# A change to a kernel

A Trainium2 kernel in raw Bass. Each change is traced through the code before it is run; then its result is given, and at the end why.

## The inputs

The reference program's inputs, by name, type and shape:

~~~text
x: float32 [64, 64, 128]
ctx_1024: float32 [64, 64, 128]
mask_Bx1xSxS2_ik1: int32 [64, 1, 64, 64]
L0_xattn_Wq: float32 [128, 1024]
L0_xattn_bq: float32 [1024]
L0_xattn_Wk: float32 [128, 1024]
L0_xattn_bk: float32 [1024]
L0_xattn_Wv: float32 [128, 1024]
L0_xattn_bv: float32 [1024]
L0_xattn_Wu: float32 [1024, 128]
L0_xattn_bu: float32 [128]
L0_ffn_Wq: float32 [16, 8, 128]
L0_ffn_bq: float32 [16, 8]
L0_ffn_Wk: float32 [16, 8, 128]
L0_ffn_bk: float32 [16, 8]
L0_ffn_Wv: float32 [16, 8, 128]
L0_ffn_bv: float32 [16, 8]
L0_ffn_We: float32 [8, 128, 128]
L0_ffn_be: float32 [8, 128]
L0_ffn_Wsw: float32 [8, 128]
L0_ffn_bsw: float32 [8]
L0_ffn_gamma: float32 [128]
L0_ffn_beta: float32 [128]
L1_xattn_Wv: float32 [128, 128]
L1_xattn_bv: float32 [128]
L1_xattn_Wk: float32 [128, 128]
L1_xattn_bk: float32 [128]
L1_xattn_Wq: float32 [128, 128]
L1_xattn_bq: float32 [128]
L1_xattn_Wo: float32 [128, 128]
L1_xattn_bo: float32 [128]
L1_ffn_W_gate: float32 [128, 8]
L1_ffn_W_in: float32 [8, 128, 512]
L1_ffn_b_in: float32 [8, 512]
L1_ffn_W_out: float32 [8, 512, 128]
L1_ffn_b_out: float32 [8, 128]
~~~

## The kernel

This version passes the check below. Parts that the changes do not touch are left out, as marked.

~~~python
from contextlib import ExitStack
import concourse.bass as bass
from concourse import mybir
F32 = mybir.dt.float32
BF16 = mybir.dt.bfloat16
I32 = mybir.dt.int32
U32 = mybir.dt.uint32
ALU = mybir.AluOpType
ACT = mybir.ActivationFunctionType
AX = mybir.AxisListType
P = 128
BATCHES, SEQ, D = 64, 64, 128
TILES = BATCHES * SEQ // P
# ... lines 14 to 16 left out
PAIRS = CHUNKS // 2
# ... lines 18 to 20 left out
EXPERTS = 8
CAPACITY = int(1.2 * BATCHES * SEQ / EXPERTS)
MLP = 512
BLOCKS = MLP // P
EPS = 1e-5
TOP = 2
REGION = BATCHES * SEQ + P
SORTED = BATCHES * SEQ * TOP // P + EXPERTS
VCOL = 2 * HD + 1
# ... lines 30 to 32 left out
W_LOADS = 2 * EXPERTS + 2
BIAS_ROWS = EXPERTS * BLOCKS + EXPERTS
X_PARTS = 4
DMA = 16
class Tile:
    def __init__(self, group, at, count=TILES, size=2):
        self.group, self.at, self.count, self.size = group, at, count, size
        self.odd = at % 2
        self.index = group * size + at if at else group * size
    def back(self, lag):
        at = self.at - lag
        groups = at // self.size
        return Tile(self.group + groups if groups else self.group, at % self.size, self.count, self.size)
    @property
    def live(self):
        return not isinstance(self.group, int) or 0 <= self.index < self.count
def wait(eng, sem, value):
    if not isinstance(value, int) or value > 0:
        eng.wait_ge(sem, value)
def apart(eng):
    eng.nop(nofuse=True)
def over_tiles(eng, step, lag, count=TILES, size=2, before_loop=None):
    first = (lag + 2 * size - 1) // size
    for s in range(first * size):
        step(Tile(s // size, s % size, count, size))
    if before_loop:
        before_loop()
    with eng.Fori(first, count // size) as group:
        for at in range(size):
            step(Tile(group, at, count, size))
    for s in range(count, count + lag):
        step(Tile(s // size, s % size, count, size))
class Memory:
# ... lines 66 to 72 left out
    def sb(self, name, shape, dt=F32):
        return self.ctx.enter_context(self.nc.sbuf_tensor(f"{self.tag}_{name}", shape, dt))
    def ps(self, name, shape, dt=F32):
        return self.ctx.enter_context(self.nc.psum_tensor(f"{self.tag}_{name}_ps", shape, dt))
    def sem(self, name):
        self.semaphores.append(self.nc.alloc_semaphore(name=f"{self.tag}_{name}"))
        return self.semaphores[-1]
# ... lines 80 to 84 left out
def wide_attention(nc, dram, keep):
    ctx = ExitStack()
    with ctx:
        m = Memory(nc, ctx, "wide")
        x, ident, eps_pow = keep["x"], keep["ident"], keep["eps_pow"]
# ... lines 90 to 115 left out
        proj_ps = [m.ps(f"proj{i}", [P, 4, P]) for i in range(2)]
        score_ps = m.ps("score", [P, PER_TILE, CHUNKS * SEQ])
        turn_ps = m.ps("turn", [P, PER_TILE, 512])
        norm_ps = m.ps("norm", [P, 512])
        up_ps = m.ps("up", [P, 512])
# ... lines 121 to 159 left out
        def _(sp):
# ... lines 161 to 175 left out
            def step(t):
                u = t.back(-2)
# ... lines 178 to 180 left out
            with sp.Fori(0, TILES // 2 - 1) as group:
                step(Tile(group, 0))
                step(Tile(group, 1))
        @block.tensor
        def _(pe):
# ... lines 186 to 194 left out
            def turn_in(t):
                pe.wait_ge(xn_done, t.index + 1)
                pe.wait_ge(ctx_loaded[t.odd], (t.group + 1) * DMA)
                wait(pe, xc_done, t.index)
                pe.transpose(norm_ps[:, 0:P], xn[:, t.odd, :], ident[:, :])
                pe.transpose(norm_ps[:, P:2 * P], ctx_in[:, t.odd, :], ident[:, :]).then_inc(turned_in, 1)
# ... lines 201 to 233 left out
            def turn_prob(t):
                pe.wait_ge(prob_done, t.index + 1)
                wait(pe, out_t_done, t.index)
                for b in range(PER_TILE):
                    for c in range(PAIRS):
                        h = b * CHUNKS + 2 * c
                        last = pe.transpose(turn_ps[:, b, c * P:(c + 1) * P], prob[:, t.odd, h:h + 2, :], ident[:, :])
                last.then_inc(prob_turned, 1)
            def mix(t):
                pe.wait_ge(prob_t_done, t.index + 1)
                pe.wait_ge(v_done, 2 * t.index + 2)
                for b in range(PER_TILE):
                    for c in range(PAIRS):
                        for h in range(2):
                            at = (2 * c + h) * SEQ
                            last = pe.matmul(turn_ps[:, b, at:at + SEQ], v_block[:, t.odd, b, c, h, :, :],
# ... lines 250 to 259 left out
            def step(t):
                now, one, two, three = t, t.back(1), t.back(2), t.back(3)
                if two.live:
                    scores(two)
# ... lines 264 to 280 left out
            over_tiles(pe, step, 3)
        @block.scalar
        def _(act):
# ... lines 284 to 330 left out
            def step(t):
                now, one, two, three = t, t.back(1), t.back(2), t.back(3)
# ... lines 333 to 336 left out
                if two.live:
                    exponent(two)
# ... lines 339 to 346 left out
            over_tiles(act, step, 3)
        @block.vector
        def _(dve):
# ... lines 350 to 402 left out
            def step(t):
                now, one, two, three = t, t.back(1), t.back(2), t.back(3)
                if two.live:
                    shift(two)
# ... lines 407 to 410 left out
                if two.live:
                    totals(two)
# ... lines 413 to 420 left out
            over_tiles(dve, step, 3, before_loop=lambda: dve.wait_ge(x_rest, (X_PARTS - 1) * DMA))
        @block.gpsimd
        def _(pool):
# ... lines 424 to 438 left out
            def step(t):
                now, two = t, t.back(2)
                if now.live:
                    scale_root(now)
                if two.live:
                    divide(two)
                if now.live:
                    bias_x(now)
            over_tiles(pool, step, 2)
def start_weight_loads(sp, dram, keep):
    ffn, attn, loaded = keep["ffn"], keep["attn"], keep["weights_loaded"]
    for n, name in enumerate(("Wq", "Wk", "Wv")):
        sp.dma_start(ffn["w_in"][:, n, :], dram[f"L0_ffn_{name}"].rearrange("h e d -> (h e) d")).then_inc(loaded, DMA)
    sp.dma_start(ffn["w_in"][:, 3:, :], dram["L0_ffn_We"].rearrange("x e d -> e x d")).then_inc(loaded, DMA)
# ... lines 453 to 459 left out
    for n, name in enumerate(("Wq", "Wk", "Wv", "Wo")):
        sp.dma_start(attn["w_in"][:, n, :], dram[f"L1_xattn_{name}"]).then_inc(loaded, DMA)
# ... lines 462 to 465 left out
def start_later_loads(sp, dram, keep):
# ... lines 467 to 470 left out
    for n in range(EXPERTS):
        sp.dma_start(keep["w_in"][:, n, :], dram["L1_ffn_W_in"][n]).then_inc(keep["w_loaded"], DMA)
        sp.dma_start(keep["w_out"][:, n, :, :],
                     dram["L1_ffn_W_out"][n].rearrange("(c m) d -> m c d", m=P)).then_inc(keep["w_loaded"], DMA)
    sp.dma_start(keep["b_rows"][0:EXPERTS * BLOCKS, :],
                 dram["L1_ffn_b_in"].rearrange("x (c m) -> (x c) m", m=P)).then_inc(keep["w_loaded"], DMA)
    sp.dma_start(keep["b_rows"][EXPERTS * BLOCKS:, :], dram["L1_ffn_b_out"]).then_inc(keep["w_loaded"], DMA)
def routed_attention(nc, dram, keep):
    ctx = ExitStack()
    with ctx:
        m = Memory(nc, ctx, "rout")
        x, ident, eps_pow = keep["x"], keep["ident"], keep["eps_pow"]
        w_in, wsw_in, bq, bk, bv, gamma, beta, bsw, be = (
            keep["ffn"][n] for n in ("w_in", "wsw_in", "bq", "bk", "bv", "gamma", "beta", "bsw", "be"))
# ... lines 485 to 491 left out
        ones = m.sb("ones", [P, P], BF16)
# ... lines 493 to 510 left out
        hid = m.sb("hid", [P, 2, D])
        hid_t = m.sb("hid_t", [P, 2, P])
# ... lines 513 to 538 left out
        small_ps = m.ps("small", [P, 512])
        qkv_ps = m.ps("qkv", [P, 4, P])
        score_ps = m.ps("score", [P, PER_TILE, CHUNKS * SEQ])
        turn_ps = m.ps("turn", [P, PER_TILE, 512])
        exp_ps = m.ps("exp", [P, EXPERTS, D])
# ... lines 544 to 555 left out
        share_done, hid_raw_done, hid_done = m.sem("share_done"), m.sem("hid_raw_done"), m.sem("hid_done")
        hid_turned, hid_t_done, routed = m.sem("hid_turned"), m.sem("hid_t_done"), m.sem("routed")
# ... lines 558 to 564 left out
        y_done, z_pre_done, z_done = m.sem("y_done"), m.sem("z_pre_done"), m.sem("z_done")
# ... lines 566 to 574 left out
        def _(pe):
            pe.wait_ge(keep["weights_loaded"], LAYER_LOADS * DMA)
            for n in range(3):
                pe.transpose(small_ps[:, n * P:(n + 1) * P], w_in[:, n, :], ident[:, :])
            pe.transpose(small_ps[:, 3 * P:3 * P + EXPERTS], wsw_in[:, :], ident[0:EXPERTS, 0:EXPERTS]).then_inc(w_turned, 1)
            for n in range(EXPERTS):
                last = pe.transpose(exp_ps[:, n, :], w_in[:, 3 + n, :], ident[:, :])
# ... lines 582 to 595 left out
            def turn_prob(t):
                pe.wait_ge(exp_done, t.index + 1)
                wait(pe, hid_raw_done, t.index)
                for b in range(PER_TILE):
                    for c in range(PAIRS):
                        h = b * CHUNKS + 2 * c
                        last = pe.transpose(turn_ps[:, b, c * P:(c + 1) * P], expo[:, t.odd, h:h + 2, :], ident[:, :])
                last.then_inc(prob_turned, 1)
            def mix(t):
                pe.wait_ge(prob_t_done, t.index + 1)
                pe.wait_ge(v_done, t.index + 1)
                for b in range(PER_TILE):
                    for c in range(PAIRS):
                        at = (b * PAIRS + c) * 2 * VCOL
                        last = pe.matmul(turn_ps[:, 0, at:at + 2 * VCOL], prob_t[:, t.odd, b, c, :],
                                         v_block[:, t.odd, b, c, :, :], start=True, stop=True)
                last.then_inc(mixed, 1)
            def turn_hidden(t):
                pe.wait_ge(hid_done, t.index + 1)
                wait(pe, order_done, t.index)
                at = t.index + 4
                pe.wait_ge(e_t_done, min(at, TILES) if isinstance(at, int) else at)
                pe.transpose(small_ps[:, P:2 * P], hid[:, t.odd, :], ident[:, :]).then_inc(hid_turned, 1)
            def experts(t, half):
                part = slice(half * 4, half * 4 + 4)
                if half == 0:
                    wait(pe, be_step, 7) if isinstance(t.group, int) else None
                    pe.wait_ge(hid_t_done, t.index + 1)
                    at = t.index + 5
                    pe.wait_ge(e_t_done, min(at, TILES) if isinstance(at, int) else at)
                    pe.matmul(small_ps[:, 256:256 + EXPERTS], hid_t[:, t.odd, :], wsw_t[:, :], start=True,
                              stop=True).then_inc(routed, 1)
                    wait(pe, parts_done, t.index)
                pe.matmul(exp_ps[:, part, :], hid_t[:, t.odd, :], w_t[:, 3 + half * 4:7 + half * 4, :], start=True,
# ... lines 630 to 632 left out
            def count(t):
# ... lines 634 to 636 left out
                pe.matmul(small_ps[:, 264:264 + EXPERTS], ones[:, :], seen[:, :], start=False, stop=True).then_inc(counted, 1)
            def turn_in(t):
# ... lines 639 to 641 left out
                pe.transpose(small_ps[:, 0:P], e_now[:, t.odd, :], ident[:, :]).then_inc(e_turned, 1)
# ... lines 643 to 650 left out
            def step(t):
                now, one, two, three, four = t, t.back(1), t.back(2), t.back(3), t.back(4)
                if one.live:
                    project_qk(one)
                if two.live:
                    scores(two)
                if now.live:
                    turn_in(now)
                if four.live:
                    turn_hidden(four)
# ... lines 661 to 664 left out
                if four.live:
                    experts(four, 0)
                if three.live:
                    mix(three)
                if four.live:
                    experts(four, 1)
                    count(four)
            over_tiles(pe, step, 4)
        @block.scalar
        def _(act):
# ... lines 675 to 683 left out
            def bring_hidden(t):
                act.wait_ge(hid_turned, t.index + 1)
                wait(act, experts_done, 2 * t.index - 2)
                act.copy(hid_t[:, t.odd, :], small_ps[:, P:2 * P]).then_inc(hid_t_done, 1)
# ... lines 688 to 699 left out
            def weigh(t):
                act.wait_ge(weight_done, t.index + 1)
                act.wait_ge(experts_done, 2 * t.index + 2)
                wait(act, y_done, t.index)
# ... lines 704 to 724 left out
            def step(t):
                now, one, three, four, five = t, t.back(1), t.back(3), t.back(4), t.back(5)
# ... lines 727 to 732 left out
                if four.live:
                    bring_hidden(four)
# ... lines 735 to 738 left out
                if four.live:
                    route_exp(four)
                if one.live:
                    bring_v(one)
            over_tiles(act, step, 5)
        @block.vector
        def _(dve):
# ... lines 746 to 822 left out
            def take_hidden(t):
# ... lines 824 to 827 left out
                wait(dve, hid_done, t.index - 1)
# ... lines 829 to 835 left out
            def finish(t):
                dve.wait_ge(parts_done, t.index + 1)
                dve.tensor_reduce(y[:, :], parts[:, :, :].rearrange("p x f -> p f x"), AX.X, ALU.add).then_inc(y_done, 1)
                dve.wait_ge(y_done, t.index + 1)
                dve.wait_ge(pass_done, t.index + 1)
                dve.scalar_tensor_tensor(z_pre[:, :], hid[:, t.odd, :], pass_on[:, 0:1], y[:, :], ALU.mult,
# ... lines 842 to 858 left out
            def step(t):
                now, two, four, five, six = t, t.back(2), t.back(4), t.back(5), t.back(6)
# ... lines 861 to 864 left out
                if four.live:
                    take_hidden(four)
# ... lines 867 to 870 left out
                if two.live:
                    mask(two)
                if four.live:
                    route(four)
                if five.live:
                    finish(five)
                if isinstance(t.group, int) and t.index < 3:
                    split_expert_bias(t.index)
            over_tiles(dve, step, 6)
        @block.gpsimd
        def _(pool):
# ... lines 882 to 884 left out
            pool.memset(ones[:, :], 1.0).then_inc(masks_done, 1)
# ... lines 886 to 917 left out
            def bias_hidden(t):
                pool.wait_ge(hid_raw_done, t.index + 1)
                wait(pool, z_pre_done, t.index - 1)
                wait(pool, hid_turned, t.index - 1)
                pool.tensor_tensor(hid[:, t.odd, :], hid_raw[:, t.odd, :], bv[:, :], ALU.add).then_inc(hid_done, 1)
# ... lines 923 to 935 left out
            def step(t):
                now, one, two, four, five, six = t, t.back(1), t.back(2), t.back(4), t.back(5), t.back(6)
# ... lines 938 to 941 left out
                if four.live:
                    bias_hidden(four)
# ... lines 944 to 949 left out
                if two.live:
                    shift(two)
                if five.live:
                    scale_z_root(five)
            over_tiles(pool, step, 6)
def masked_attention(nc, dram, keep):
    ctx = ExitStack()
    with ctx:
        m = Memory(nc, ctx, "mask")
        x, ident, eps_pow = keep["x"], keep["ident"], keep["eps_pow"]
        w_in, bq, bk, bv, bo = (keep["attn"][n] for n in ("w_in", "bq", "bk", "bv", "bo"))
# ... lines 961 to 981 left out
        turn_in_ps = m.ps("turn_in", [P, 4, P])
        qk_ps = m.ps("qk", [P, 4, P])
        score_ps = m.ps("score", [P, PER_TILE, CHUNKS * SEQ])
        turn_ps = m.ps("turn", [P, PER_TILE, 512])
        v_ps = m.ps("v", [P, 512])
        mix_ps = m.ps("mix", [P, 512])
# ... lines 988 to 1006 left out
        def _(sp):
            sp.dma_start(ctx_in[:, 0, :], ctx_tiles[0]).then_inc(ctx_loaded[0], DMA)
            sp.dma_start(ctx_in[:, 1, :], ctx_tiles[1]).then_inc(ctx_loaded[1], DMA)
            def step(t):
                u = t.back(-2)
                sp.wait_ge(turned_in, t.index + 1)
                sp.dma_start(ctx_in[:, u.odd, :], ctx_tiles[u.index]).then_inc(ctx_loaded[u.odd], DMA)
            with sp.Fori(0, TILES // 2 - 1) as group:
                step(Tile(group, 0))
                step(Tile(group, 1))
        @block.tensor
        def _(pe):
            for n in range(4):
                last = pe.transpose(turn_in_ps[:, n, :], w_in[:, n, :], ident[:, :])
# ... lines 1021 to 1034 left out
            def turn_prob(t):
                pe.wait_ge(exp_done, t.index + 1)
                wait(pe, prob_t_done, t.index)
                for b in range(PER_TILE):
                    for c in range(PAIRS):
                        h = b * CHUNKS + 2 * c
                        last = pe.transpose(turn_ps[:, b, c * P:(c + 1) * P], expo[:, t.odd, h:h + 2, :], ident[:, :])
                last.then_inc(prob_turned, 1)
            def mix(t):
# ... lines 1044 to 1046 left out
                for b in range(PER_TILE):
                    for c in range(PAIRS):
                        at = (b * PAIRS + c) * 2 * VCOL
                        last = pe.matmul(mix_ps[:, at:at + 2 * VCOL], prob_t[:, t.odd, b, c, :],
                                         v_block[:, t.odd, b, c, :, :], start=True, stop=True)
                last.then_inc(mixed, 1)
            def turn_out(t):
                pe.wait_ge(out_done, t.index + 1)
                wait(pe, x_done, t.index)
                pe.transpose(turn_in_ps[:, 2, :], out[:, t.odd, :], ident[:, :]).then_inc(out_turned, 1)
            def up(t):
                pe.wait_ge(out_t_done, t.index + 1)
                at = t.index + 6
                pe.wait_ge(xc_done, min(at, TILES) if isinstance(at, int) else at)
                pe.matmul(turn_in_ps[:, 3, :], out_t[:, t.odd, :], w_t[:, 3, :], start=True, stop=True).then_inc(up_done, 1)
            def turn_in(t):
                pe.wait_ge(xn_done, t.index + 1)
                pe.wait_ge(ctx_loaded[t.odd], (t.group + 1) * DMA)
                wait(pe, xc_done, t.index)
                wait(pe, x_done, t.index - 5)
                pe.transpose(turn_in_ps[:, 0, :], xn[:, t.odd, :], ident[:, :])
                pe.transpose(turn_in_ps[:, 1, :], ctx_in[:, t.odd, :], ident[:, :]).then_inc(turned_in, 1)
# ... lines 1069 to 1076 left out
            def step(t):
                now, one, two, three, four, five, six = t, t.back(1), t.back(2), t.back(3), t.back(4), t.back(5), t.back(6)
# ... lines 1079 to 1082 left out
                if two.live:
                    project_v(two)
                if four.live:
                    mix(four)
                if two.live:
                    scores(two)
# ... lines 1089 to 1094 left out
            over_tiles(pe, step, 6)
        @block.scalar
        def _(act):
# ... lines 1098 to 1130 left out
            def step(t):
                now, one, two, three, five = t, t.back(1), t.back(2), t.back(3), t.back(5)
                if one.live:
                    bring_qk(one)
                if two.live:
                    bring_v(two)
# ... lines 1137 to 1144 left out
            over_tiles(act, step, 5)
        @block.vector
        def _(dve):
# ... lines 1148 to 1208 left out
            def step(t):
                now, one, two, four, six, seven = t, t.back(1), t.back(2), t.back(4), t.back(6), t.back(7)
# ... lines 1211 to 1217 left out
                if four.live:
                    take_out(four)
# ... lines 1220 to 1223 left out
                if two.live:
                    mask(two)
            over_tiles(dve, step, 7)
        @block.gpsimd
        def _(pool):
# ... lines 1229 to 1257 left out
            def step(t):
                now, one, three, four = t, t.back(1), t.back(3), t.back(4)
# ... lines 1260 to 1267 left out
                if four.live:
                    bias_out(four)
            over_tiles(pool, step, 4)
def select_experts(nc, dram, keep):
    ctx = ExitStack()
    with ctx:
        m = Memory(nc, ctx, "sel")
        x, ident, eps_pow = keep["x"], keep["ident"], keep["eps_pow"]
        share, table, b_parts = keep["share"], keep["table"], keep["b_parts"]
        GROUP = 4
# ... lines 1278 to 1281 left out
        ones = m.sb("ones", [P, P], BF16)
# ... lines 1283 to 1307 left out
        before = m.sb("before", [P, TILES, EXPERTS])
# ... lines 1309 to 1322 left out
        index = m.sb("index", [P, SORTED])
        past = m.sb("past", [P, SORTED, EXPERTS])
        owner = m.sb("owner", [P, SORTED])
        own = m.sb("own", [P, SORTED, EXPERTS])
        from_row = m.sb("from_row", [P, SORTED])
        spare = m.sb("spare", [P, SORTED])
# ... lines 1329 to 1331 left out
        turn_ps = [m.ps(f"turn{i}", [P, GROUP, P]) for i in range(2)]
        logit_ps = m.ps("logit", [P, GROUPS, GROUP, EXPERTS])
        in_tile_ps = m.ps("in_tile", [P, PICKS])
        tile_ps = m.ps("tile", [P, PICKS])
# ... lines 1336 to 1338 left out
        xn_kept, turned, xn_t_done, gated = m.sem("xn_kept"), m.sem("turned"), m.sem("xn_t_done"), m.sem("gated")
# ... lines 1340 to 1347 left out
        def _(sp):
# ... lines 1349 to 1354 left out
            for n in range(3):
                sp.dma_start(b_parts[32 * n:32 * n + 1, :], bias_part[:, n, :]).then_inc(bias_loaded, DMA)
# ... lines 1357 to 1359 left out
        def _(pe):
            pe.wait_ge(loaded, DMA)
            def turn(g):
                pe.wait_ge(xn_done, g.index + 1)
                wait(pe, xn_t_done, g.index - 1)
                for n in range(GROUP):
                    last = pe.transpose(turn_ps[g.odd][:, n, :], xn_now[:, g.odd, n, :], ident[:, :])
                last.then_inc(turned, 1)
# ... lines 1368 to 1372 left out
            def step(g):
                two = g.back(2)
                if two.live:
                    gate(two)
                if g.live:
                    turn(g)
            over_tiles(pe, step, 2, GROUPS)
# ... lines 1380 to 1383 left out
            pe.matmul(tile_ps[:, :], ones[:, :], picks, start=True, stop=True).then_inc(counted, 1)
        @block.scalar
        def _(act):
            def bring(g):
                act.wait_ge(turned, g.index + 1)
# ... lines 1389 to 1397 left out
            over_tiles(act, group_step, 0, GROUPS)
            act.wait_ge(chosen, 13)
            act.activation(second[:, :], less[:, :], ACT.Exp).then_inc(second_done, 1)
            def fill(t):
                wait(act, scattered[t.odd], t.group * TOP * DMA)
                act.copy(rows_out[:, t.odd, :, 0:D], many(xn[:, t.index, :], TOP, 1)).then_inc(rows_filled, 1)
            over_tiles(act, fill, 0)
        @block.vector
        def _(dve):
# ... lines 1407 to 1416 left out
            for g, part in enumerate(groups):
                if g >= 2:
                    dve.wait_ge(turned, g - 1)
# ... lines 1420 to 1422 left out
            dve.wait_ge(keep["w_loaded"], W_LOADS * DMA)
# ... lines 1424 to 1474 left out
            def fill(t):
                wait(dve, scattered[t.odd], t.group * TOP * DMA)
# ... lines 1477 to 1496 left out
            dve.tensor_tensor(start[:, :], end[:, :], tiles[:, :], ALU.subtract).then_inc(plan, 1)
            dve.tensor_tensor(past[:, :, :], many(index[:, :], EXPERTS), many(end[:, :], SORTED, 1), ALU.is_ge).then_inc(plan, 1)
            dve.wait_ge(plan, 7)
            dve.tensor_reduce(owner[:, :], past[:, :, :], AX.X, ALU.add).then_inc(plan, 1)
            dve.scalar_tensor_tensor(first_row[:, :], start[:, :], -float(P), region[:, :], ALU.mult, ALU.add).then_inc(plan, 1)
            dve.wait_ge(plan, 9)
            dve.tensor_tensor(own[:, :, :], many(owner[:, :], EXPERTS), many(number[:, :], SORTED, 1),
                              ALU.is_equal).then_inc(plan, 1)
            dve.wait_ge(plan, 10)
            dve.tensor_tensor(own[:, :, :], own[:, :, :], many(first_row[:, :], SORTED, 1), ALU.mult).then_inc(plan, 1)
            dve.wait_ge(plan, 11)
            dve.tensor_reduce(from_row[:, :], own[:, :, :], AX.X, ALU.add).then_inc(plan, 1)
            dve.tensor_scalar(spare[:, :], owner[:, :], float(EXPERTS), None, ALU.is_ge).then_inc(plan, 1)
            dve.tensor_scalar(table[:, 0, :], owner[:, :], float(EXPERTS - 1), None, ALU.min).then_inc(plan, 1)
            dve.tensor_scalar(blank_first[:, :], end[:, EXPERTS - 1:EXPERTS], -float(P), float(EXPERTS * REGION),
                              ALU.mult, ALU.add).then_inc(plan, 1)
            dve.wait_ge(plan, 15)
            dve.scalar_tensor_tensor(from_row[:, :], index[:, :], float(P), from_row[:, :], ALU.mult, ALU.add).then_inc(plan, 1)
            dve.wait_ge(plan, 16)
            dve.scalar_tensor_tensor(table[:, 1, :], spare[:, :], blank_first[:, 0:1], from_row[:, :], ALU.mult,
                                     ALU.add).then_inc(plan, 1)
            def later(t):
                if t.live and (not isinstance(t.group, int) or t.index >= 2):
                    fill(t)
            over_tiles(dve, later, 0)
        @block.gpsimd
        def _(pool):
            pool.memset(b_parts[:, :].bitcast(U32), 0).then_inc(zeroed, 1)
            pool.memset(upto[:, :], 1.0).then_inc(filled, 1)
            pool.memset(not_first[:, :, :], 1.0).then_inc(filled, 1)
            pool.memset(blank[:, :, :], 0.0).then_inc(filled, 1)
            pool.memset(ones[:, :], 1.0).then_inc(ready, 1)
            pool.memset(unit[:, :], 1.0).then_inc(ready, 1)
            pool.iota(number[:, :], pattern=[[1, EXPERTS]], base=0, channel_multiplier=0,
                      allow_small_or_imprecise_dtypes=True).then_inc(ready, 1)
            pool.iota(number_up[:, :], pattern=[[1, EXPERTS]], base=EXPERTS, channel_multiplier=0,
                      allow_small_or_imprecise_dtypes=True).then_inc(ready, 1)
            pool.iota(region[:, :], pattern=[[REGION, EXPERTS]], base=0, channel_multiplier=0,
                      allow_small_or_imprecise_dtypes=True).then_inc(ready, 1)
            pool.iota(lane[:, :], pattern=[[0, 1]], base=0, channel_multiplier=1,
                      allow_small_or_imprecise_dtypes=True).then_inc(ready, 1)
            pool.iota(steps[:, :], pattern=[[P, TILES]], base=0, channel_multiplier=0,
                      allow_small_or_imprecise_dtypes=True).then_inc(ready, 1)
            pool.iota(index[:, :], pattern=[[1, SORTED]], base=0, channel_multiplier=0,
                      allow_small_or_imprecise_dtypes=True).then_inc(filled, 1)
            pool.iota(token[:, :, :], pattern=[[P * TOP, TILES], [1, TOP]], base=0, channel_multiplier=TOP).then_inc(filled, 1)
            pool.wait_ge(filled, 5)
            pool.affine_select(out=upto[:, :], in_=upto[:, :], compare_op=ALU.is_ge, fill=0.0, base=0,
                               pattern=[[1, P]], channel_multiplier=-1).then_inc(ready, 1)
            pool.affine_select(out=not_first[:, :, :], in_=not_first[:, :, :], compare_op=ALU.not_equal, fill=0.0, base=0,
                               pattern=[[0, EXPERTS], [1, TILES]], channel_multiplier=0).then_inc(ready, 1)
            pool.iota(blank[:, :, D:ROW].rearrange("p n o -> p (n o)").bitcast(I32), pattern=[[P, 2 * EXPERTS]],
                      base=TILES * P * TOP, channel_multiplier=1).then_inc(ready, 1)
            pool.wait_ge(ready, 10)
            pool.wait_ge(var_done, 1)
            pool.tensor_tensor(rstd[:, :], var_eps[:, :], eps_pow[:, 0:1].to_broadcast([P, TILES]), ALU.pow).then_inc(rstd_done, 1)
            def scatter(t):
                pool.wait_ge(rows_filled, t.index + 1)
                pool.wait_ge(targets_filled, t.index + 1)
                apart(pool)
                for k in range(TOP):
                    pool.indirect_dma_start(keep["sorted"], bass.IndirectOffsetOnAxis(ap=row_now[:, t.odd, k:k + 1], axis=0),
                                            rows_out[:, t.odd, k, :], None).then_inc(scattered[t.odd], DMA)
            over_tiles(pool, scatter, 0)
            pool.wait_ge(plan, 2)
            for n in range(EXPERTS):
                pool.indirect_dma_start(keep["sorted"], bass.IndirectOffsetOnAxis(ap=pad_i[:, n:n + 1], axis=0),
                                        blank[:, n, :], None).then_inc(padded, DMA)
            pool.wait_ge(padded, EXPERTS * DMA)
            for o in range(2):
                pool.wait_ge(scattered[o], TILES // 2 * TOP * DMA)
            pool.wait_ge(plan, 17)
def run_experts(nc, dram, keep):
    ctx = ExitStack()
    with ctx:
        m = Memory(nc, ctx, "run")
        ident, w_in, w_out, b_parts, table = (keep[n] for n in ("ident", "w_in", "w_out", "b_parts", "table"))
        BUFS = 4
        ones = m.sb("ones", [96, P], BF16)
        xs = m.sb("xs", [P, BUFS, ROW])
# ... lines 1577 to 1594 stand in the diff
        @block.sync
        def _(sp):
            def load(t):
                wait(sp, turned, t.index - BUFS + 1)
                wait(sp, target_taken, t.index - BUFS + 1)
                at = sp.value_load(table[0:1, 1, t.index:t.index + 1] if isinstance(t.index, int) else
                                   table[0:1, 1, bass.ds(t.index, 1)], min_val=0, max_val=EXPERTS * (REGION + P) - P)
                sp.dma_start(xs[:, t.at, :], sorted_rows[bass.ds(at, P), :]).then_inc(xs_loaded[t.at], DMA)
            over_tiles(sp, load, 0, SORTED, BUFS)
        @block.tensor
        def _(pe):
            pe.wait_ge(keep["w_loaded"], W_LOADS * DMA)
            pe.wait_ge(ready, 1)
            def owner(t):
                return pe.value_load(table[0:1, 0, bass.ds(t.index, 1)], min_val=0, max_val=EXPERTS - 1)
            def turn(t):
                pe.wait_ge(xs_loaded[t.at], (t.group + 1) * DMA)
                wait(pe, xs_t_done, t.index)
# ... lines 1613 to 1627 stand in the diff
                pe.matmul(y_ps[t.odd][:, 0:D], ones[:, :], b_parts[:, bass.ds(n * D + EXPERTS * MLP, D)], start=True, stop=False)
                for c in range(BLOCKS):
                    last = pe.matmul(y_ps[t.odd][:, 0:D], hid_t[:, t.odd, c, :], w_out[:, n, c, :],
# ... lines 1631 to 1648 stand in the diff
                one = t.back(1)
                if t.live:
                    act.wait_ge(turned, t.index + 1)
                    wait(act, hid_summed, t.index - 1)
# ... lines 1653 to 1682 stand in the diff
                pool.wait_ge(y_done, t.index + 1)
                pool.wait_ge(target_done, t.index + 1)
                apart(pool)
                pool.indirect_dma_start(keep["result"], bass.IndirectOffsetOnAxis(ap=target[:, t.at:t.at + 1], axis=0),
                                        y[:, t.at, :], None).then_inc(stored[t.at], DMA)
            over_tiles(pool, store, 0, SORTED, BUFS)
            for i in range(BUFS):
                pool.wait_ge(stored[i], SORTED // BUFS * DMA)
def combine(nc, dram, keep, out):
    ctx = ExitStack()
    with ctx:
        m = Memory(nc, ctx, "comb")
        x, share = keep["x"], keep["share"]
        GROUP, BUFS = 4, 4
        GROUPS = TILES // GROUP
        got = [m.sb(f"got{i}", [P, GROUP, TOP, D]) for i in range(BUFS)]
        gathered = [m.sem(f"gathered{i}") for i in range(BUFS)]
        weighed, first_done, x_done, written = m.sem("weighed"), m.sem("first_done"), m.sem("x_done"), m.sem("written")
        out_tiles = out.rearrange("b s d -> (b s) d").rearrange("(t p) d -> p t d", p=P)
        result = keep["result"][0:TILES * P * TOP, :].rearrange("(t p k) d -> p t k d", p=P, k=TOP)
        block = ctx.enter_context(nc.Block())
        @block.sync
        def _(sp):
            for g in range(GROUPS):
                part = slice(g * GROUP, (g + 1) * GROUP)
                if g >= BUFS:
                    sp.wait_ge(x_done, g - BUFS + 1)
                sp.dma_start(got[g % BUFS][:, :, :, :], result[:, part, :, :]).then_inc(gathered[g % BUFS], DMA)
        @block.vector
        def _(dve):
            for g in range(GROUPS):
                part, now = slice(g * GROUP, (g + 1) * GROUP), got[g % BUFS]
                dve.wait_ge(gathered[g % BUFS], (g // BUFS + 1) * DMA)
                dve.tensor_tensor(now[:, :, :, :], now[:, :, :, :], many(share[:, part, :], D, 3), ALU.mult).then_inc(weighed, 1)
                dve.wait_ge(weighed, g + 1)
                dve.tensor_tensor(x[:, part, :], x[:, part, :], now[:, :, 0, :], ALU.add).then_inc(first_done, 1)
                dve.wait_ge(first_done, g + 1)
                dve.tensor_tensor(x[:, part, :], x[:, part, :], now[:, :, 1, :], ALU.add).then_inc(x_done, 1)
        @block.scalar
        def _(act):
            for g in range(GROUPS):
                part = slice(g * GROUP, (g + 1) * GROUP)
                act.wait_ge(x_done, g + 1)
                act.dma_start(out_tiles[:, part, :], x[:, part, :]).then_inc(written, DMA)
            act.wait_ge(keep["mask_loaded"], 2 * DMA)
            act.wait_ge(written, GROUPS * DMA)
def setup(nc, dram, keep):
    x, ident, eps_pow = keep["x"], keep["ident"], keep["eps_pow"]
    x_tiles = dram["x"].rearrange("b s d -> (b s) d").rearrange("(t p) d -> p t d", p=P)
    with nc.Block() as block:
        @block.sync
        def _(sp):
            part = slice(0, TILES // X_PARTS)
            sp.dma_start(x[:, part, :], x_tiles[:, part, :]).then_inc(keep["x_loaded"], DMA)
        @block.gpsimd
        def _(pool):
            pool.memset(eps_pow[:, :], -0.5).then_inc(keep["ident_ready"], 1)
            pool.memset(ident[:, :], 0.0).then_inc(keep["ident_ready"], 1)
            pool.wait_ge(keep["ident_ready"], 2)
            pool.affine_select(out=ident[:, :], in_=ident[:, :], compare_op=ALU.not_equal, fill=1.0, base=0,
                               pattern=[[-1, P]], channel_multiplier=1).then_inc(keep["ident_ready"], 1)
def network(nc, dram, out):
    ctx = ExitStack()
    with ctx:
        m = Memory(nc, ctx, "net")
        keep = {
            "x": m.sb("x", [P, TILES, D]), "ident": m.sb("ident", [P, P]), "eps_pow": m.sb("eps_pow", [P, 1]),
            "mask": m.sb("mask", [P, TILES, PER_TILE * SEQ], I32), "x_loaded": m.sem("x_loaded"),
            "mask_loaded": m.sem("mask_loaded"), "ident_ready": m.sem("ident_ready"), "ident_count": 3,
            "ffn": {
                "w_in": m.sb("ffn_w", [P, 3 + EXPERTS, D]), "wsw_in": m.sb("ffn_wsw", [EXPERTS, D]),
                "bq": m.sb("ffn_bq", [P, 1]), "bk": m.sb("ffn_bk", [P, 1]), "bv": m.sb("ffn_bv", [P, D]),
                "gamma": m.sb("gamma", [P, D]), "beta": m.sb("beta", [P, D]), "bsw": m.sb("bsw", [P, EXPERTS]),
                "be": m.sb("be", [P, EXPERTS * D]),
            },
            "attn": {
                "w_in": m.sb("attn_w", [P, 4, D]), "bq": m.sb("attn_bq", [P, 1]), "bk": m.sb("attn_bk", [P, 1]),
                "bv": m.sb("attn_bv", [P, D]), "bo": m.sb("attn_bo", [P, D]),
            },
            "weights_loaded": m.sem("weights_loaded"),
            "w_in": m.sb("w_in", [P, EXPERTS, MLP]), "w_out": m.sb("w_out", [P, EXPERTS, BLOCKS, D]),
            "b_rows": m.sb("b_rows", [BIAS_ROWS, P]), "w_loaded": m.sem("w_loaded"),
            "stats": m.sb("stats", [P, TILES, 6]), "share": m.sb("share", [P, TILES, TOP]), "table": m.sb("table", [P, 2, SORTED], I32),
# ... lines 1766 to 1772 left out
        keep["b_parts"] = m.sb("b_parts", [96, EXPERTS * (MLP + D)], BF16)
# ... lines 1774 to 1795 left out
~~~

## The check

Each version is built for the chip and then run in the instruction-level simulator with its race detector on. The run must end, and the outputs must be finite and agree with the reference within bounds. A version can fail by a data race, a semaphore race, a deadlock, NaN or inf, wrong values, a read of memory that it has not written, or a refusal by the build. The simulator fills memory that was never written with NaN and refuses most reads of bytes that still belong to an earlier tile.

## Change 1, to the kernel above

~~~diff
--- before.py
+++ after.py
@@ -1577,18 +1577,17 @@
         target_new = m.sb("target_new", [P, BUFS], I32)
         target = m.sb("target", [P, BUFS], I32)
         xs_t = m.sb("xs_t", [P, 2, P])
-        hid = m.sb("hid", [P, 2, MLP])
+        w_own = m.sb("w_own", [P, 2, MLP])
         hid_t = m.sb("hid_t", [P, 2, BLOCKS, P])
         y = m.sb("y", [P, BUFS, D])
         turn_ps = m.ps("turn", [P, 512])
-        hid_ps = [m.ps(f"hid{i}", [P, MLP]) for i in range(2)]
         hid_t_ps = [m.ps(f"hid_t{i}", [P, BLOCKS, P]) for i in range(2)]
         y_ps = [m.ps(f"y{i}", [P, 512]) for i in range(2)]
         ready = m.sem("ready")
         xs_loaded = [m.sem(f"xs_loaded{i}") for i in range(BUFS)]
         stored = [m.sem(f"stored{i}") for i in range(BUFS)]
-        turned, xs_t_done, hid_summed, hid_done = m.sem("turned"), m.sem("xs_t_done"), m.sem("hid_summed"), m.sem("hid_done")
-        hid_turned, hid_t_done, y_summed, y_done = m.sem("hid_turned"), m.sem("hid_t_done"), m.sem("y_summed"), m.sem("y_done")
+        turned, xs_t_done, hid_summed, hid_t_done = m.sem("turned"), m.sem("xs_t_done"), m.sem("hid_summed"), m.sem("hid_t_done")
+        w_own_done, y_summed, y_done = m.sem("w_own_done"), m.sem("y_summed"), m.sem("y_done")
         target_taken, target_done = m.sem("target_taken"), m.sem("target_done")
         sorted_rows = keep["sorted"]
         block = ctx.enter_context(nc.Block())
@@ -1613,15 +1612,14 @@
                 pe.transpose(turn_ps[:, 0:P], xs[:, t.at, 0:D], ident[:, :]).then_inc(turned, 1)
             def widen(t, n):
                 pe.wait_ge(xs_t_done, t.index + 1)
-                wait(pe, hid_done, t.index - 1)
-                pe.matmul(hid_ps[t.odd][:, :], ones[:, :], b_parts[:, bass.ds(n * MLP, MLP)], start=True, stop=False)
-                pe.matmul(hid_ps[t.odd][:, :], xs_t[:, t.odd, :], w_in[:, n, :], start=False, stop=True).then_inc(hid_summed, 1)
-            def turn_hidden(t):
-                pe.wait_ge(hid_done, t.index + 1)
+                pe.wait_ge(w_own_done, t.index + 1)
                 wait(pe, hid_t_done, t.index - 1)
                 for c in range(BLOCKS):
-                    last = pe.transpose(hid_t_ps[t.odd][:, c, :], hid[:, t.odd, c * P:(c + 1) * P], ident[:, :])
-                last.then_inc(hid_turned, 1)
+                    pe.matmul(hid_t_ps[t.odd][:, c, :], b_parts[:, bass.ds(n * MLP + c * P, P)], ones[:, :],
+                              start=True, stop=False)
+                    last = pe.matmul(hid_t_ps[t.odd][:, c, :], w_own[:, t.odd, c * P:(c + 1) * P], xs_t[:, t.odd, :],
+                                     start=False, stop=True)
+                last.then_inc(hid_summed, 1)
             def narrow(t, n):
                 pe.wait_ge(hid_t_done, t.index + 1)
                 wait(pe, y_done, t.index - 1)
@@ -1631,18 +1629,16 @@
                                      start=False, stop=(c == BLOCKS - 1))
                 last.then_inc(y_summed, 1)
             def step(t):
-                one, three, four = t.back(1), t.back(3), t.back(4)
-                last = owner(four) if four.live else None
+                one, three = t.back(1), t.back(3)
+                last = owner(three) if three.live else None
                 first = owner(one) if one.live else None
-                if three.live:
-                    turn_hidden(three)
                 if t.live:
                     turn(t)
-                if four.live:
-                    narrow(four, last)
+                if three.live:
+                    narrow(three, last)
                 if one.live:
                     widen(one, first)
-            over_tiles(pe, step, 4, SORTED, BUFS)
+            over_tiles(pe, step, 3, SORTED, BUFS)
         @block.scalar
         def _(act):
             def step(t):
@@ -1653,30 +1649,33 @@
                     act.copy(xs_t[:, t.odd, :], turn_ps[:, 0:P]).then_inc(xs_t_done, 1)
                 if one.live:
                     act.wait_ge(hid_summed, one.index + 1)
-                    wait(act, hid_turned, one.index - 1)
-                    act.activation(hid[:, one.odd, :], hid_ps[one.odd][:, :], ACT.Gelu).then_inc(hid_done, 1)
+                    wait(act, y_summed, one.index - 1)
+                    act.activation(hid_t[:, one.odd, :, :], hid_t_ps[one.odd][:, :, :], ACT.Gelu).then_inc(hid_t_done, 1)
             over_tiles(act, step, 1, SORTED, BUFS)
         @block.vector
         def _(dve):
             dve.memset(ones[:, :], 1.0).then_inc(ready, 1)
+            dve.wait_ge(keep["w_loaded"], W_LOADS * DMA)
             def step(t):
-                three, four = t.back(3), t.back(4)
+                two, three = t.back(2), t.back(3)
+                if t.live:
+                    n = dve.value_load(table[0:1, 0, t.index:t.index + 1] if isinstance(t.index, int) else
+                                       table[0:1, 0, bass.ds(t.index, 1)], min_val=0, max_val=EXPERTS - 1)
+                    wait(dve, hid_summed, t.index - 1)
+                    dve.tensor_copy(w_own[:, t.odd, :], w_in[:, n, :]).then_inc(w_own_done, 1)
                 if t.live:
                     dve.wait_ge(xs_loaded[t.at], (t.group + 1) * DMA)
                     wait(dve, target_done, t.index - BUFS + 1)
                     dve.tensor_copy(target_new[:, t.at:t.at + 1], xs[:, t.at, D:ROW].bitcast(I32)).then_inc(target_taken, 1)
+                if two.live:
+                    dve.wait_ge(target_taken, two.index + 1)
+                    wait(dve, stored[two.at], two.group * DMA)
+                    dve.tensor_copy(target[:, two.at:two.at + 1], target_new[:, two.at:two.at + 1]).then_inc(target_done, 1)
                 if three.live:
-                    dve.wait_ge(hid_turned, three.index + 1)
-                    wait(dve, y_summed, three.index - 1)
-                    dve.tensor_copy(hid_t[:, three.odd, :, :], hid_t_ps[three.odd][:, :, :]).then_inc(hid_t_done, 1)
-                    dve.wait_ge(target_taken, three.index + 1)
+                    dve.wait_ge(y_summed, three.index + 1)
                     wait(dve, stored[three.at], three.group * DMA)
-                    dve.tensor_copy(target[:, three.at:three.at + 1], target_new[:, three.at:three.at + 1]).then_inc(target_done, 1)
-                if four.live:
-                    dve.wait_ge(y_summed, four.index + 1)
-                    wait(dve, stored[four.at], four.group * DMA)
-                    dve.tensor_copy(y[:, four.at, :], y_ps[four.odd][:, 0:D]).then_inc(y_done, 1)
-            over_tiles(dve, step, 4, SORTED, BUFS)
+                    dve.tensor_copy(y[:, three.at, :], y_ps[three.odd][:, 0:D]).then_inc(y_done, 1)
+            over_tiles(dve, step, 3, SORTED, BUFS)
         @block.gpsimd
         def _(pool):
             def store(t):
~~~

### Trace

1. Hunks in order.
 - Allocations: `hid` becomes `w_own` [P,2,MLP], the same size; the two `hid_ps` banks go; `hid_done` and `hid_turned` go; `w_own_done` appears.
 - PE `widen`: writes `hid_t_ps` directly, four blocks, with `b_parts` and `w_own` as stationary operands. `turn_hidden` is removed.
 - PE `step`: `narrow` moves from lag 4 to lag 3.
 - ACT: Gelu goes from `hid_t_ps` to `hid_t`, guarded by `y_summed`.
 - DVE: waits for weights, copies the owner's `w_in` into `w_own`, makes the target copy at lag 2 and the y copy at lag 3.

2. Shapes and arithmetic. The matmul is lhsT.T @ rhs. `w_own[:, t.odd, c*P:(c+1)*P]` is [D=128, 128 hidden] and `xs_t[:, t.odd, :]` is [128 features, 128 tokens], so the output is [hidden, token], which is what the old transpose left in `hid_t`. The bias matmul has lhsT `b_parts[:, ds(n*MLP + c*P, P)]` [96,128] and rhs `ones` [96,128], both BF16 on the same 96 partitions. Each hidden row gets its bias sum for every token. Gelu is elementwise, so applying it after this orientation gives the same values.

3. Does a `start=True` for block c=1 destroy block c=0 in the same bank? `hid_t_ps[i]` is 4*128 fp32 = 2 KiB, one bank. The PSUM page of the Trainium skill states that the first-matmul flag clears the bank's bits and not its data. Block 0 has had both its matmuls before block 1 starts, and matmuls complete in program order. No open group is cleared, because each pair is adjacent.

4. Operand legality. `b_parts` is now stationary at a register-held start; before, register-held operands were in moving position. The largest offset is 7*512 + 384 + 128 = 4096, inside 8*640 = 5120 columns. The start is a multiple of 128 elements, hence aligned. The fp32 weight is copied to a fixed `w_own`, so the fp32 stationary has a static address. The Trainium skill does not say whether a BF16 stationary may have a register start; it remains the one unsettled operand. The ACT read of [P,4,P] from PSUM and the fp32 DVE SBUF copy are ordinary. PSUM falls from 7 banks to 5, and SBUF is unchanged.

5. First reads of new data. `w_in` is loaded under `w_loaded`, and DVE now has `dve.wait_ge(keep["w_loaded"], W_LOADS * DMA)` before any copy. `table` is read by `value_load` on DVE; PE and SP already read the same table in this phase, after the earlier phase whose DVE writes ended with `plan` 17, awaited by Pool. `ones` is memset on DVE, and PE waits `ready` 1. `w_own` slot t.odd is read after `pe.wait_ge(w_own_done, t.index + 1)`.

6. Reuse of `w_own`: may DVE overwrite a slot while PE still reads it? For tile 2 DVE waits `hid_summed` >= 1, which widen(0)'s last matmul posts. For tile 10 it waits 9, so tile 8 is done. For tile 71 it waits 70, so tile 69 is done. The increment sits on the final engine instruction, so earlier blocks have finished. Distance two equals the two slots.

7. `hid_t_ps` reuse: widen(t) waits `hid_t_done` >= t-1, so Gelu of t-2 has read that bank. Gelu(t) waits `hid_summed` >= t+1. During Gelu(t), PE may write the other bank for t+1; t+2 must await `hid_t_done` t+1. No PE write meets the ACT read in one bank.

8. `hid_t` reuse: Gelu(t) waits `y_summed` >= t-1, so narrow(t-2) has consumed the slot. narrow(t) waits `hid_t_done` >= t+1. `xs_t` reuse: ACT still waits `hid_summed` >= t-1 before copying tile t, and that increment still marks the last reader of `xs_t`. The removed `hid_done` and `hid_turned` waits guarded only the removed hidden buffer and its transposes.

9. `y_ps`, `y`, `target`. narrow(t) waits `y_done` >= t-1. DVE's y copy waits `y_summed` t+1 and `stored[at]` >= group*16; for tile 5 that is 16, store(1) complete. The target copy of tile 6 waits `stored[2]` >= 16, store(2) complete, so slot 2 is free. Store(6) needs both `target_done` 7 and `y_done` 7. Each `stored` semaphore has only one DMA in flight, since the next store in a slot needs a copy that waited for the previous one. `target_new` tile 6 waits `target_done` >= 3, so slot 2's reader is finished.

10. Can the engines lock? At step s:
 - PE does turn(s), narrow(s-3), widen(s-1).
 - ACT does xs_t(s), Gelu(s-1).
 - DVE does w_own(s), taken(s), target(s-2), y(s-3).

 For s=10: w_own(10) needs widen(8), in PE step 9. That step needs w_own(8), DVE step 8, and narrow(6), which needs Gelu(6), ACT step 7, and y(4), DVE step 7. PE step 10 narrow(7) needs Gelu(7), ACT step 8. Gelu(9) in ACT step 10 needs widen(9) and `y_summed` 8, narrow(7), both in PE step 10. DVE y(7) in step 10 needs narrow(7). target(8) needs store(4), which needs y(4) from DVE step 7. load(10) needs `turned` and `target_taken` 7, that is tile 6. Every edge leads to an earlier step or an earlier engine position, so there is no cycle.

11. Loop ends. SORTED = 8192/128 + 8 = 72. With lag 3 and size 4, first = (3+7)//4 = 2: tiles 0–7 in the prologue, groups 2–17 in the loop, tails 72, 73, 74. Tail 72 does narrow(69), widen(71), target(70), y(69); tail 73 does narrow(70), target(71), y(70); tail 74 does narrow(71), y(71). PE and DVE both use lag 3, so all 72 tiles are summed and copied. ACT's lag 1 reaches Gelu(71) at tail 72. In the loop, `back(3)` at 0 gives group-1, at 1, with parity 1, equal to the parity of index-3.

12. DVE neighbours: `w_own` and `target_new` are disjoint. The target copy's read-after-write on DVE is closed by `dve.wait_ge(target_taken, two.index + 1)`. One register load per tile on DVE replaces none; PE keeps two per step. The Trainium skill does not give a register limit.

13. Weighing. No race, cycle or value fault was found. The riskiest new access is the register-addressed BF16 stationary `b_parts`: its bounds and alignment close, but its legality rests on no stated line. The `w_own` overwrite is closed by `wait(dve, hid_summed, t.index - 1)`. A pass is forecast, with a build refusal as the chief alternative.

Verdict before the run: it passes the check (chance of passing: 80 in 100).

### Result

The version passed the check.

## Why change 1 passed

A near version was refused by the build:

~~~text
AssertionError: a register-held lhsT / LDWEIGHTS address is not supported with float32 operands
  line 1639, in _: over_tiles(pe, step, 3, SORTED, BUFS)
  line 57, in over_tiles: step(Tile(s // size, s % size, count, size))
  line 1638, in step: widen(one, first)
  line 1618, in widen: last = pe.matmul(hid_t_ps[t.odd][:, c, :], w_in[:, n, c * P:(c + 1) * P], xs_t[:, t.odd, :],
~~~

From that version to this one:

~~~diff
--- before.py
+++ after.py
@@ -1578,4 +1578,5 @@
         target = m.sb("target", [P, BUFS], I32)
         xs_t = m.sb("xs_t", [P, 2, P])
+        w_own = m.sb("w_own", [P, 2, MLP])
         hid_t = m.sb("hid_t", [P, 2, BLOCKS, P])
         y = m.sb("y", [P, BUFS, D])
@@ -1587,5 +1588,5 @@
         stored = [m.sem(f"stored{i}") for i in range(BUFS)]
         turned, xs_t_done, hid_summed, hid_t_done = m.sem("turned"), m.sem("xs_t_done"), m.sem("hid_summed"), m.sem("hid_t_done")
-        y_summed, y_done = m.sem("y_summed"), m.sem("y_done")
+        w_own_done, y_summed, y_done = m.sem("w_own_done"), m.sem("y_summed"), m.sem("y_done")
         target_taken, target_done = m.sem("target_taken"), m.sem("target_done")
         sorted_rows = keep["sorted"]
@@ -1612,9 +1613,10 @@
             def widen(t, n):
                 pe.wait_ge(xs_t_done, t.index + 1)
+                pe.wait_ge(w_own_done, t.index + 1)
                 wait(pe, hid_t_done, t.index - 1)
                 for c in range(BLOCKS):
                     pe.matmul(hid_t_ps[t.odd][:, c, :], b_parts[:, bass.ds(n * MLP + c * P, P)], ones[:, :],
                               start=True, stop=False)
-                    last = pe.matmul(hid_t_ps[t.odd][:, c, :], w_in[:, n, c * P:(c + 1) * P], xs_t[:, t.odd, :],
+                    last = pe.matmul(hid_t_ps[t.odd][:, c, :], w_own[:, t.odd, c * P:(c + 1) * P], xs_t[:, t.odd, :],
                                      start=False, stop=True)
                 last.then_inc(hid_summed, 1)
@@ -1654,6 +1656,12 @@
         def _(dve):
             dve.memset(ones[:, :], 1.0).then_inc(ready, 1)
+            dve.wait_ge(keep["w_loaded"], W_LOADS * DMA)
             def step(t):
                 two, three = t.back(2), t.back(3)
+                if t.live:
+                    n = dve.value_load(table[0:1, 0, t.index:t.index + 1] if isinstance(t.index, int) else
+                                       table[0:1, 0, bass.ds(t.index, 1)], min_val=0, max_val=EXPERTS - 1)
+                    wait(dve, hid_summed, t.index - 1)
+                    dve.tensor_copy(w_own[:, t.odd, :], w_in[:, n, :]).then_inc(w_own_done, 1)
                 if t.live:
                     dve.wait_ge(xs_loaded[t.at], (t.group + 1) * DMA)
~~~

The change could most easily have broken at the stationary operand of the second matmul in `widen`. Turning the product round makes the expert's weights stationary, and the expert `n` comes from `value_load`, so `w_in[:, n, c * P:(c + 1) * P]` would be a float32 lhsT at a register-held address. The near version wrote exactly that, and the build refused it: "a register-held lhsT / LDWEIGHTS address is not supported with float32 operands", naming that line. The rule comes from the message.

Here the register that indexes `w_in` stays on DVE: `dve.tensor_copy(w_own[:, t.odd, :], w_in[:, n, :])` reads `w_in` at `n`, and PE reads `w_own[:, t.odd, c * P:(c + 1) * P]`, whose address does not depend on `n`. `b_parts` keeps a register-held stationary address, but it is BF16, outside the message's wording, and this version built.

The copy adds a hand-over in each direction. `pe.wait_ge(w_own_done, t.index + 1)` makes PE wait for the filled slot. `wait(dve, hid_summed, t.index - 1)` makes tile t's copy wait until the matmuls of tile t-2, the slot's last readers, have finished. `dve.wait_ge(keep["w_loaded"], W_LOADS * DMA)` orders the first copy after the weight loads.

The trace in hindsight. The forecast was right. Step 4 decided it: the fp32 weight is copied to `w_own`, which leaves PE a stationary address free of `n`; steps 5 and 6 close the copy's ordering. Step 10's "`target_taken` 7, that is tile 6" holds: load(10) waits for 10 - 4 + 1 = 7, which tile 6 posts. Recounted, the rest holds too: 5 PSUM banks, 72 tiles, first = 2, and 4096 as the end of the bias columns that `widen` reads (the last column is 4095). Step 4's doubt about a register-held BF16 stationary is settled for the build and the simulator; no run on a chip is shown. Step 5 rests partly on left-out lines for the earlier table work.

To carry over. When a change swaps matmul operands so that weights chosen by a register become stationary, check the dtype of that operand: float32 at a register-held address is refused by the build. If a copy to a fixed buffer replaces it, check the waits both for filling and for reusing each slot.
